# Alternative bounds-check and element-type forms for some of the indirect row gathers

A Trainium2 kernel in Tile, reviewed for correctness before it was run.

## The reference

~~~python
import numpy as np
import jax
import jax.numpy as jnp
def _softmax(x, axis=-1):
    return jax.nn.softmax(x, axis=axis)
def _gelu(x):
    return jax.nn.gelu(x, approximate=True)
def _silu(x):
    return jax.nn.silu(x)
def _sigmoid(x):
    return jax.nn.sigmoid(x)
def _layernorm(x, axis=-1, eps=1e-05):
    m = jnp.mean(x, axis=axis, keepdims=True)
    v = jnp.var(x, axis=axis, keepdims=True)
    return (x - m) / jnp.sqrt(v + eps)
def _scatter_add(tgt, idx, src, axis=0):
    return tgt.at[idx].add(src)
def _segment_sum(src, seg, n):
    return jax.ops.segment_sum(src, seg, n)
kernel_name = 'mk_gnn_preln_d1_gnn_r8_3d1fe4'
def setup_inputs(seed: int=0):
    np.random.seed(seed)
    _w = jnp.asarray
    def _rec_inputs():
        import jax
        import jax.numpy as jnp
        _gk = jax.random.key(seed)
        x = -0.0002117 + 1 * jax.random.normal(jax.random.fold_in(_gk, 1), (12500, 256), jnp.float32)
        src = jax.random.randint(jax.random.fold_in(_gk, 2), (200000,), 0, 12500, jnp.int32)
        dst = jax.random.randint(jax.random.fold_in(_gk, 3), (200000,), 0, 12500, jnp.int32)
        _o = jnp.argsort(dst, stable=True)
        src = src[_o]
        dst = dst[_o]
        return (x, src, dst)
    x, src, dst = _rec_inputs()
    def _L0_gnn_setup():
        import jax, jax.numpy as jnp
        import numpy as np
        N = 12500
        D = 256
        E = 37500
        BN_EPS = 1e-05
        def _batchnorm(x, gamma, beta):
            mean = jnp.mean(x, axis=0)
            var = jnp.var(x, axis=0)
            return (x - mean) * jax.lax.rsqrt(var + BN_EPS) * gamma + beta
        key = jax.random.key(seed)
        ks = jax.random.split(key, 8)
        h = jax.random.normal(ks[0], (N, D), dtype=jnp.float32)
        edge_index = jax.random.randint(ks[1], (2, E), 0, N, dtype=jnp.int64)
        W1 = jax.random.normal(ks[2], (D, 2 * D), dtype=jnp.float32) / np.sqrt(D)
        b1 = jnp.zeros((2 * D,), dtype=jnp.float32)
        g1 = jnp.ones((2 * D,), dtype=jnp.float32)
        bt1 = jnp.zeros((2 * D,), dtype=jnp.float32)
        W2 = jax.random.normal(ks[3], (2 * D, D), dtype=jnp.float32) / np.sqrt(2 * D)
        b2 = jnp.zeros((D,), dtype=jnp.float32)
        g2 = jnp.ones((D,), dtype=jnp.float32)
        bt2 = jnp.zeros((D,), dtype=jnp.float32)
        eps_gin = jnp.zeros((), dtype=jnp.float32)
        return {'h': h, 'edge_index': edge_index, 'W1': W1, 'b1': b1, 'g1': g1, 'bt1': bt1, 'W2': W2, 'b2': b2, 'g2': g2, 'bt2': bt2, 'eps_gin': eps_gin}
    _L0_gnn_all = _L0_gnn_setup()
    _L0_gnn_in = {k: v for k, v in _L0_gnn_all.items() if k in ('W1', 'b1', 'g1', 'bt1', 'W2', 'b2', 'g2', 'bt2', 'eps_gin')}
    del _L0_gnn_all
    return {'x': x, 'src': src, 'dst': dst, 'L0_gnn_W1': _L0_gnn_in['W1'], 'L0_gnn_b1': _L0_gnn_in['b1'], 'L0_gnn_g1': _L0_gnn_in['g1'], 'L0_gnn_bt1': _L0_gnn_in['bt1'], 'L0_gnn_W2': _L0_gnn_in['W2'], 'L0_gnn_b2': _L0_gnn_in['b2'], 'L0_gnn_g2': _L0_gnn_in['g2'], 'L0_gnn_bt2': _L0_gnn_in['bt2'], 'L0_gnn_eps_gin': _L0_gnn_in['eps_gin']}
def reference(x, src, dst, L0_gnn_W1, L0_gnn_b1, L0_gnn_g1, L0_gnn_bt1, L0_gnn_W2, L0_gnn_b2, L0_gnn_g2, L0_gnn_bt2, L0_gnn_eps_gin):
    import jax
    import jax.numpy as jnp
    def _L0_gnn_ref(h, edge_index, W1, b1, g1, bt1, W2, b2, g2, bt2, eps_gin):
        import jax, jax.numpy as jnp
        import numpy as np
        N = 12500
        D = 256
        E = 37500
        BN_EPS = 1e-05
        def _batchnorm(x, gamma, beta):
            mean = jnp.mean(x, axis=0)
            var = jnp.var(x, axis=0)
            return (x - mean) * jax.lax.rsqrt(var + BN_EPS) * gamma + beta
        src, dst = (edge_index[0], edge_index[1])
        agg = jax.ops.segment_sum(h[src], dst, num_segments=N)
        z = (1.0 + eps_gin) * h + agg
        t = jnp.dot(z, W1) + b1
        t = jax.nn.relu(_batchnorm(t, g1, bt1))
        conv_out = jnp.dot(t, W2) + b2
        out = jax.nn.relu(_batchnorm(conv_out + h, g2, bt2))
        return out
    edge_index = jnp.stack([src, dst])
    h = jnp.maximum(_layernorm(x, axis=-1), 0.0)
    x = x + _L0_gnn_ref(h, edge_index, L0_gnn_W1, L0_gnn_b1, L0_gnn_g1, L0_gnn_bt1, L0_gnn_W2, L0_gnn_b2, L0_gnn_g2, L0_gnn_bt2, L0_gnn_eps_gin)
    return x
_drawn_inputs = setup_inputs
def setup_inputs(seed=0):
    import zlib
    import numpy as np
    out = dict(_drawn_inputs(seed))
    spreads = {'L0_gnn_b1': (0.0, 0.8),
     'L0_gnn_g1': (1.0, 0.2),
     'L0_gnn_bt1': (0.0, 0.302),
     'L0_gnn_b2': (0.0, 0.8),
     'L0_gnn_g2': (1.0, 0.2),
     'L0_gnn_bt2': (0.0, 0.1)}
    factors = {}
    for name, (base, spread) in spreads.items():
        noise = np.random.default_rng([zlib.crc32(name.encode()), seed]).standard_normal(out[name].shape)
        drawn = base * np.exp(spread * noise) if base else spread * noise
        out[name] = jnp.asarray(drawn.astype(out[name].dtype))
    for name, factor in factors.items():
        out[name] = (out[name] * factor).astype(out[name].dtype)
    return out
~~~

## The kernel before

This version passed the check below.

Parts that the change does not touch are left out, as marked.

~~~python
from contextlib import ExitStack
import concourse.bass as bass
import concourse.tile as tile
from concourse import mybir
from concourse._compat import with_exitstack
F32 = mybir.dt.float32
I32 = mybir.dt.int32
U8 = mybir.dt.uint8
AF = mybir.ActivationFunctionType
OP = mybir.AluOpType
PSUM = bass.MemoryType.PSUM
DRAM = bass.MemoryType.DRAM
P = 128
R = 4
EPS = 1e-5
GT = 12
MARGIN = 64
AHEAD = 4
LEAD = 30
EARLY = 2
LOW = 8
LOADS = 16
SP_PACE = (9, 1)
ACT_PACE = (9, 1)
SPARE = 4
XIN = 10
XMORE = 4
SLICES = 8
COPIES = 2
GROUP = 4
GAHEAD = 3
CLOSE = 5
@with_exitstack
def kernel_body(
    ctx: ExitStack,
    tc: tile.TileContext,
    x: bass.AP,
    src: bass.AP,
    dst: bass.AP,
    w1: bass.AP,
    b1: bass.AP,
    g1: bass.AP,
    bt1: bass.AP,
    w2: bass.AP,
    b2: bass.AP,
    g2: bass.AP,
    bt2: bass.AP,
    eps_gin: bass.AP,
    out: bass.AP,
):
    nc = tc.nc
    N, D = x.shape
    E = src.shape[0]
    H = w1.shape[1]
    DC = D // P
    HC = H // P
    CH = P * R
    NCH = -(-N // CH)
    assert N % R == 0 and E // P >= LEAD * GT
    chunks = []
    for g in range(NCH):
        rows = min(CH, N - g * CH)
        chunks.append((g * CH, rows // R))
    NTILE = -(-E // P)
    full_tiles = E // P
    left = E - full_tiles * P
    NG = -(-NTILE // GT)
    assert max(LEAD, NCH) < NG - CLOSE
    STEP = -(-N * P * GT // E)
    WIDE = P + 2 * MARGIN
    NBLK = -(-max(NTILE, NG * GT) // P)
    PU = -(-max(NTILE, NG * GT) // NBLK)
    consts = ctx.enter_context(tc.tile_pool(name="consts", bufs=1))
    dram = ctx.enter_context(tc.tile_pool(name="dram", bufs=1, space=DRAM))
    h_tab = dram.tile([N, D], F32, name="h_tab")
    def move(eng, sb, table, g, store):
        n0, w = chunks[g]
        full = w - w % 16
        for p0, p1 in ((0, full), (full, w)):
            if p0 == p1:
                continue
            side = table[n0 + p0 * R : n0 + p1 * R, :].rearrange("(p c) d -> p c d", c=R)
            if store:
                eng.dma_start(side, sb[p0:p1])
            else:
                eng.dma_start(sb[p0:p1], side)
    jp = consts.tile([P, P], I32, name="jp")
    nc.gpsimd.iota(jp, pattern=[[1, P]], base=0, channel_multiplier=-1)
    ident = consts.tile([P, P], F32, name="ident")
    nc.vector.tensor_scalar(ident, jp, 0.0, None, op0=OP.is_equal)
    ones = consts.tile([P, 1], F32, name="ones")
    nc.vector.memset(ones, 1.0)
    epst = consts.tile([P, 1], F32, name="epst")
    nc.vector.memset(epst, EPS)
    srcT = consts.tile([P, NBLK * P], I32, name="srcT")
    dstT = consts.tile([P, NBLK * P], F32, name="dstT")
    shift = consts.tile([P, NG], F32, name="shift")
    base = consts.tile([P, NG], F32, name="base")
    flag = consts.tile([1, 1], I32, name="flag")
    col_i = consts.tile([P, WIDE], I32, name="col_i")
    row_i = consts.tile([P, 1], I32, name="row_i")
    srcE = consts.tile([P, EARLY * GT], I32, name="srcE")
    lands = [
        (consts.tile([P, LOW, D], F32, name=f"gta{k}"), consts.tile([P, GT - LOW, D], F32, name=f"gtb{k}"))
        for k in range(EARLY)
    ]
    early = [((0, LOW, a), (LOW, GT, b)) for a, b in lands]
    def slots(ga, t, n=1):
        for lo, hi, tile_ in ga:
            if lo <= t < hi:
                assert t + n <= hi
                return tile_[:, t - lo : t - lo + n, :]
    def slot(ga, t):
        return slots(ga, t)[:, 0, :]
    def relative(to):
        nc.vector.tensor_tensor(
            to[:, : NG * GT].rearrange("p (g t) -> p g t", t=GT),
            dstT[:, : NG * GT].rearrange("p (g t) -> p g t", t=GT),
            base.unsqueeze(2).to_broadcast([P, NG, GT]),
            op=OP.subtract,
        )
    gin = consts.tile([P, 1], F32, name="gin")
    gin1 = consts.tile([P, 1], F32, name="gin1")
    w1s = consts.tile([P, DC, H], F32, name="w1s")
    w2s = consts.tile([P, HC, D], F32, name="w2s")
    vec_list = [(b1, HC), (g1, HC), (bt1, HC), (b2, DC), (g2, DC), (bt2, DC)]
    VN = sum(n for _, n in vec_list)
    vrows = consts.tile([VN, P], F32, name="vrows")
    vcols = consts.tile([P, VN], F32, name="vcols")
# ... lines 130 to 135 left out
    with ExitStack() as es:
        raw = es.enter_context(tc.tile_pool(name="raw", bufs=1))
        ps_t = es.enter_context(tc.tile_pool(name="ps_t", bufs=3, space=PSUM))
        ps_v = es.enter_context(tc.tile_pool(name="ps_v", bufs=1, space=PSUM))
        PART = NBLK * P
# ... lines 141 to 143 left out
        ahead = raw.tile([EARLY * GT, P], I32, name="ahead")
        nc.sync.dma_start(ahead, src[: EARLY * GT * P].rearrange("(p e) -> p e", e=P))
        aheadf = raw.tile([EARLY * GT, P], F32, name="aheadf")
        nc.vector.tensor_copy(aheadf, ahead)
        pe = ps_v.tile([P, EARLY * GT], F32, name="pe")
        nc.tensor.transpose(pe, aheadf, ident[: EARLY * GT, : EARLY * GT])
        placed = nc.vector.tensor_copy(srcE, pe)
        with tc.issue_after(placed.ins):
            raws = {}
            for name, arr in (("d", dst), ("s", src)):
                raws[name] = ti = raw.tile([P, PART], I32, name="rawi_" + name)
# ... lines 155 to 160 left out
            if PU < P:
                nc.gpsimd.memset(dstT[:, PU * NBLK :], 0.0)
                nc.gpsimd.memset(srcT[:, PU * NBLK :], 0)
            for name, to in (("d", dstT), ("s", srcT)):
                tf = raw.tile([P, PART], F32, name="rawf_" + name)
                columns = to[:, : PU * NBLK].rearrange("p (q b) -> p b q", b=NBLK)
                for b0 in range(0, NBLK, 4):
                    m = min(4, NBLK - b0)
                    if name == "d":
                        nc.vector.tensor_copy(tf[:PU, b0 * P : (b0 + m) * P], raws[name][:PU, b0 * P : (b0 + m) * P])
                    else:
                        nc.scalar.copy(tf[:PU, b0 * P : (b0 + m) * P], raws[name][:PU, b0 * P : (b0 + m) * P])
                    pt = ps_t.tile([P, 4, P], F32, name="pt")
                    for b in range(m):
                        nc.tensor.transpose(pt[:, b, :PU], tf[:PU, (b0 + b) * P : (b0 + b + 1) * P], ident[:PU, :PU])
                    if name == "d":
                        nc.vector.tensor_copy(columns[:, b0 : b0 + m, :], pt[:, :m, :PU])
                    else:
                        nc.scalar.copy(columns[:, b0 : b0 + m, :], pt[:, :m, :PU])
        first = raw.tile([P, P], F32, name="first")
        nc.gpsimd.memset(first, 0.0)
        nc.gpsimd.memset(first[0:1, :], 1.0)
        pb = ps_v.tile([P, NG], F32, name="pb")
# ... lines 184 to 187 left out
        place = raw.tile([P, NG], I32, name="place")
# ... lines 189 to 191 left out
        for i in range(EARLY):
            for t in reversed(range(GT)):
                nc.gpsimd.indirect_dma_start(
                    out=slot(early[i], t), out_offset=None, in_=x,
                    in_offset=bass.IndirectOffsetOnAxis(ap=srcE[:, i * GT + t : i * GT + t + 1], axis=0),
                )
        nc.vector.tensor_sub(shift, pb, place)
        nc.vector.tensor_copy(base, pb)
        rel = raw.tile([P, NG * GT], F32, name="rel")
        relative(rel)
        below = raw.tile([P, NG * GT], F32, name="below")
        top = raw.tile([P, 3], F32, name="top")
        cnt = raw.tile([P, 6], F32, name="cnt")
        nc.vector.memset(cnt, 0.0)
        ends = raw.tile([P, 2], F32, name="ends")
        for k, end in enumerate((P, 2 * MARGIN + 1)):
            nc.vector.memset(ends[:, k : k + 1], float(1 - end))
        zero = raw.tile([P, 1], F32, name="zero")
        nc.vector.memset(zero, 0.0)
        checks = [(rel, 0, P, full_tiles, 0), (shift, 0, P, NG, 1)]
        if left:
            checks.append((rel, full_tiles, left, 1, 0))
        for k, (v, t0, rows, n, e) in enumerate(checks):
            nc.scalar.activation(
                below[:rows, :n], v[:rows, t0 : t0 + n], AF.Relu, bias=zero[:rows], scale=-1.0,
                accum_out=cnt[:rows, 2 * k : 2 * k + 1],
            )
            nc.vector.reduce_max(top[:rows, k : k + 1], v[:rows, t0 : t0 + n], axis=mybir.AxisListType.X)
            nc.vector.tensor_scalar(
                cnt[:rows, 2 * k + 1 : 2 * k + 2], top[:rows, k : k + 1], ends[:rows, e : e + 1], 0.0,
                op0=OP.add, op1=OP.max,
            )
        pc = ps_v.tile([P, 6], F32, name="pc")
        nc.tensor.matmul(pc[:1, :], lhsT=ones, rhs=cnt, start=True, stop=True)
        both = raw.tile([1, 6], F32, name="both")
        nc.vector.tensor_copy(both, pc[:1, :])
        some = raw.tile([1, 1], F32, name="some")
        nc.vector.reduce_sum(some, both, axis=mybir.AxisListType.X)
        nc.vector.tensor_scalar(flag, some, 1.0, None, op0=OP.min)
        nc.scalar.dma_start(
            gin, bass.AP(tensor=eps_gin.tensor, offset=eps_gin.offset, ap=[[0, P], [1, 1]])
        )
        at = 0
# ... lines 235 to 239 left out
        pv = ps_v.tile([P, VN], F32, name="pv")
        nc.tensor.transpose(pv, vrows, ident[:VN, :VN])
        nc.scalar.copy(vcols, pv)
        nc.vector.tensor_scalar(gin1, gin, 1.0, None, op0=OP.add)
    st1 = consts.tile([P, HC, NCH, 6], F32, name="st1")
    st2 = consts.tile([P, DC, NCH, 6], F32, name="st2")
    mv1 = consts.tile([P, HC, 2], F32, name="mv1")
    mv2 = consts.tile([P, DC, 2], F32, name="mv2")
    def norm(pool, st, mv, count, gamma, beta, bias, tag):
        for f in range(count):
            nc.vector.bn_aggr(mv[:, f, :], st[:, f].rearrange("p g s -> p (g s)"))
        sc = pool.tile([P, count], F32, name="sc" + tag)
        of = pool.tile([P, count], F32, name="of" + tag)
        sd = pool.tile([P, count], F32, name="sd" + tag)
        mean = pool.tile([P, count], F32, name="mean" + tag)
# ... lines 255 to 262 left out
    def layernorm(ln, xt, w, ht):
        st = ln.tile([P, R, 6], F32, name="st")
        mv = ln.tile([P, R, 2], F32, name="mv")
# ... lines 266 to 268 left out
        sd = ln.tile([P, R], F32, name="sd")
        nc.scalar.activation(sd[:w], mv[:w, :, 1], AF.Sqrt, bias=epst[:w])
        rs = ln.tile([P, R], F32, name="rs")
        nc.vector.reciprocal(rs[:w], sd[:w])
        nb = ln.tile([P, R], F32, name="nb")
# ... lines 274 to 280 left out
    def fast():
# ... lines 282 to 285 left out
        def pieces(g):
            whole = sum(rows == P for _, rows in parts[g])
            yield 0, whole, P
            for c, rows in parts[g][whole:]:
                yield c, c + 1, rows
        def carry(eng, sb, table, g, store):
            n0 = chunks[g][0]
            for c0, c1, rows in pieces(g):
                if c0 == c1:
                    continue
                side = table[n0 + c0 * P : n0 + (c1 - 1) * P + rows, :].rearrange("(c p) d -> p c d", p=rows)
                if store:
                    eng.dma_start(side, sb[:rows, c0:c1, :])
                else:
                    eng.dma_start(sb[:rows, c0:c1, :], side)
        with ExitStack() as fs:
            keep = fs.enter_context(tc.tile_pool(name="keep", bufs=1))
            h_cols = dram.tile([NCH, P, DC, CH], F32, name="h_cols")
            t_tab = dram.tile([NCH, P, HC, CH], F32, name="t_tab")
            with ExitStack() as es:
                ln = es.enter_context(tc.tile_pool(name="ln", bufs=2))
                gat = es.enter_context(tc.tile_pool(name="gat", bufs=AHEAD + 1 - EARLY))
                sel = es.enter_context(tc.tile_pool(name="sel", bufs=2))
                zcp = es.enter_context(tc.tile_pool(name="zc", bufs=4))
                tsp = es.enter_context(tc.tile_pool(name="ts", bufs=4))
                ps_i = es.enter_context(tc.tile_pool(name="ps_i", bufs=1, space=PSUM))
                ps_s = es.enter_context(tc.tile_pool(name="ps_s", bufs=3, space=PSUM))
                ps_z = es.enter_context(tc.tile_pool(name="ps_z", bufs=2, space=PSUM))
                ps_t = es.enter_context(tc.tile_pool(name="ps_t2", bufs=2, space=PSUM))
                es.enter_context(tc.manual_schedule())
                col = ps_i.tile([P, WIDE], F32, name="col")
                nc.vector.tensor_copy(col, col_i)
                row = keep.tile([P, 1], F32, name="row")
                nc.vector.tensor_copy(row, row_i)
                relative(dstT)
                nc.vector.tensor_scalar(shift, shift, row, None, op0=OP.add)
                def settle(v, pairs, rows, to, tag):
                    n = 2 * pairs
                    st = sel.tile([P, n, 3], F32, name="st" + tag)
# ... lines 325 to 330 left out
                    sd = sel.tile([P, n], F32, name="sd" + tag)
                    nc.scalar.activation(sd, st[:, :, 2], AF.Sqrt, bias=epst, scale=1.0 / D)
                    rs = sel.tile([P, n], F32, name="rs" + tag)
                    nc.vector.reciprocal(rs, sd)
                    nb = sel.tile([P, n], F32, name="nb" + tag)
                    nc.vector.scalar_tensor_tensor(nb, st[:, :, 1], -1.0, rs, op0=OP.mult, op1=OP.mult)
                    for c in reversed(range(rows)):
                        nc.scalar.activation(
                            slot(to, c), slot(v, c), AF.Relu, bias=nb[:, c : c + 1], scale=rs[:, c : c + 1]
                        )
                class Fetcher:
                    def __init__(self, eng, kind, table, pace, begin, end, slots, tag):
                        self.eng, self.kind, self.slots, self.tag, self.begin = eng, kind, slots, tag, begin
                        self.bytes = table.rearrange("n d -> (n d)").bitcast(U8)
                        self.over, self.per = pace
                        self.rows = P * len(slots)
# ... lines 347 to 353 left out
                    def numbers(self):
                        self.at = sel.tile([len(self.groups), self.rows], I32, name="at_" + self.tag, bufs=1)
# ... lines 356 to 360 left out
                    def offsets(self):
                        nc.vector.tensor_scalar(self.at, self.at, float(4 * D), None, op0=OP.mult)
                    def step(self, i):
                        upto = (i + 1 - self.begin) * self.rows * self.per // self.over
# ... lines 365 to 368 left out
                    def fetch(self, k, b):
                        g = self.groups[k]
                        if b == 0:
                            self.tiles[g] = sel.tile([P, len(self.slots), D], F32, name="one_" + self.tag, bufs=3)
                            self.sems[g] = tc.alloc_semaphore(f"rows_{self.tag}{k}")
                        _, at = nc.values_load_multi_w_load_instructions(
                            self.at[k : k + 1, b : b + LOADS], engines=[self.kind], min_val=0,
                            max_val=(N - 1) * 4 * D,
                            skip_runtime_bounds_check_because="node numbers are below N",
                        )
                        for q, v in enumerate(at, b):
                            d = self.eng.dma_start(
                                self.tiles[g][q % P : q % P + 1, q // P, :].bitcast(U8),
                                self.bytes[bass.ds(v, 4 * D)].rearrange("(o e) -> o e", o=1),
                            )
                            d.then_inc(self.sems[g], 16)
                            tc.no_tile_sem_insts.add(d.ins.name)
                            tc.add_to_no_dep_group(f"{self.tag}{g}", d.ins)
                    def use(self, eng, g):
                        wait = eng.wait_ge(self.sems.pop(g), 16 * self.rows)
                        tc.declare_fence(wait.ins, group=f"{self.tag}{g}")
                        return self.tiles.pop(g)
                sp, act = mybir.EngineType.SP, mybir.EngineType.Activation
                hf = Fetcher(nc.sync, sp, h_tab, SP_PACE, LEAD - AHEAD + 1, NG - 1, (0,), "s")
                af = Fetcher(nc.scalar, act, h_tab, ACT_PACE, LEAD - AHEAD + 1, NG - CLOSE, (1,), "a")
                def alone(i):
                    return {f.slots[0]: f for f in (hf, af) if i in f.groups}
                xts, hts, pcs = {}, {}, {}
                def x_chunk(g):
                    if g >= NCH:
                        return
                    n = chunks[g][1] * R
                    xts[g] = ln.tile([P, R, D], F32, name="xt", bufs=4)
                    if n < CH:
                        nc.vector.memset(xts[g], 0.0)
                    carry(nc.sync, xts[g], x, g, store=False)
                def h_chunk(g):
                    count = len(parts[g])
                    hts[g] = ln.tile([P, R, D], F32, name="ht", bufs=3)
                    settle(((0, R, xts.pop(g)),), -(-count // 2), count, ((0, R, hts[g]),), "c")
                    carry(nc.scalar, hts[g], h_tab, g, store=True)
                    x_chunk(g + 3)
                def turn(g):
                    ht = hts.pop(g)
                    pcs[g] = []
                    for d in range(DC):
                        ph = ps_t.tile([P, CH], F32, name="ph")
                        for c in range(len(parts[g])):
                            nc.tensor.transpose(
                                ph[:, c * P : (c + 1) * P], ht[:, c, d * P : (d + 1) * P], ident
                            )
                        pcs[g].append(ph)
                def turn_out(g):
                    n = chunks[g][1] * R
                    hc = ln.tile([P, DC, CH], F32, name="hc")
                    for d, ph in enumerate(pcs.pop(g)):
                        if d % 2:
                            nc.scalar.copy(hc[:, d, :n], ph[:, :n])
                        else:
                            nc.vector.tensor_copy(hc[:, d, :n], ph[:, :n])
                    nc.sync.dma_start(h_cols[g, :, :, :n], hc[:, :, :n])
                groups = [(t0, min(GT, NTILE - t0)) for t0 in range(0, NTILE, GT)]
                gathered = {i: early[i] for i in range(EARLY)}
                def gather(i):
                    t0, n = groups[i]
                    k = i % (AHEAD + 1)
                    ga = early[k] if k < EARLY else ((0, GT, gat.tile([P, GT, D], F32, name="gt")),)
                    for t in reversed(range(t0, t0 + n)):
                        if t - t0 in alone(i):
                            continue
                        rows = left if t == full_tiles else P
                        nc.gpsimd.indirect_dma_start(
                            out=slot(ga, t - t0)[:rows], out_offset=None, in_=x if i < LEAD else h_tab,
                            in_offset=bass.IndirectOffsetOnAxis(ap=srcT[:rows, t : t + 1], axis=0),
                        )
                    gathered[i] = ga
                def span(i):
                    return STEP * i - MARGIN, STEP * i - MARGIN + WIDE
                def reach(i):
                    lo, hi = span(i)
                    return range(max(lo, 0) // CH, -(-min(hi, N) // CH))
                zc, ohs, summed, zss, ats, placed, slices = {}, {}, {}, {}, {}, {}, {}
                def z_load(c):
                    n = chunks[c][1] * R
                    zc[c] = zcp.tile([P, DC, CH], F32, name="zc")
                    nc.sync.dma_start(zc[c][:, :, :n], h_cols[c, :, :, :n])
                def z_scale(c, own=False):
                    n = chunks[c][1] * R
                    if own:
                        nc.vector.tensor_scalar(zc[c][:, :, :n], zc[c][:, :, :n], gin1, None, op0=OP.mult)
                    else:
                        nc.scalar.activation(zc[c][:, :, :n], zc[c][:, :, :n], AF.Copy, scale=gin1)
                def edges(i):
                    t0, n = groups[i]
                    ohs[i] = sel.tile([P, GT, P], F32, name="oh", bufs=3)
                    nc.vector.tensor_tensor(
                        ohs[i][:, :n, :],
                        col[:, :P].unsqueeze(1).to_broadcast([P, n, P]),
                        dstT[:, t0 : t0 + n].unsqueeze(2).to_broadcast([P, n, P]),
                        op=OP.is_equal,
                    )
                def sums(i, among=()):
                    t0, n = groups[i]
                    ga, oh = gathered.pop(i), ohs.pop(i)
                    ps = ps_s.tile([P, D], F32, name="ps")
                    order = list(reversed(range(n)))
                    own = alone(i)
                    order.sort(key=lambda j: j in own)
                    at = {(k + 1) * n // (len(among) + 1): work for k, work in enumerate(among)}
                    for k, j in enumerate(order):
                        if k in at:
                            at[k]()
                        rows = left if t0 + j == full_tiles else P
                        fetched = own[j].use(nc.tensor, i)[:, 0, :] if j in own else slot(ga, j)
                        nc.tensor.matmul(
                            ps, lhsT=oh[:rows, j, :], rhs=fetched[:rows], start=(j == order[0]), stop=(j == order[-1])
                        )
                    summed[i] = ps
                def hold(i, copy=nc.scalar.copy):
                    zss[i] = sel.tile([P, D], F32, name="zs", bufs=3)
                    copy(zss[i], summed.pop(i))
                def spots(i):
                    ats[i] = sel.tile([P, WIDE], F32, name="at", bufs=3)
                    nc.vector.tensor_scalar(ats[i], col, shift[:, i : i + 1], None, op0=OP.is_equal)
                def put(i):
                    zs, at = zss.pop(i), ats.pop(i)
                    pz = ps_z.tile([P, DC, WIDE], F32, name="pz2")
                    for d in range(DC):
                        nc.tensor.matmul(
                            pz[:, d, :], lhsT=zs[:, d * P : (d + 1) * P], rhs=at, start=True, stop=True
                        )
                    placed[i] = pz
                def add(i):
                    lo, hi = span(i)
                    pz = placed.pop(i)
                    for c in reach(i):
                        a, b = max(lo, c * CH, 0), min(hi, (c + 1) * CH, N)
                        side = zc[c][:, :, a - c * CH : b - c * CH]
                        nc.vector.tensor_add(side, pz[:, :, a - lo : b - lo], side)
                def slice_of(c, f):
                    n = chunks[c][1] * R
                    ph = ps_t.tile([P, CH], F32, name="ph")
# ... lines 511 to 518 left out
                def take(c, f, copy=nc.scalar.copy):
# ... lines 520 to 522 left out
                    ts = tsp.tile([P, CH], F32, name="ts")
# ... lines 524 to 536 left out
                for c in range(NCH):
                    k = min(max(first(c) + 1, c + 2), NG - CLOSE - 1)
                    loads.setdefault(k, []).append(c)
                    scales.setdefault(min(max(first(c) + 3, c + 3), NG - CLOSE), []).append(c)
                    assert c + 1 < k <= first(c) + 4 and c < LEAD - AHEAD
                added = whole = 0
                for i in range(NG - CLOSE):
# ... lines 544 to 552 left out
                    while added <= i - 4:
                        add(added)
                        added += 1
                    copy = nc.vector.tensor_copy if i > af.begin else nc.scalar.copy
                    for c, f in taken:
                        take(c, f, copy)
# ... lines 559 to 562 left out
                    if i < NCH:
                        h_chunk(i)
                    if i + 1 < LEAD:
                        settle(gathered[i + 1], GT // 2, GT, gathered[i + 1], "g")
                    for c in scales.get(i, ()):
# ... lines 568 to 624 left out
            late = fs.enter_context(tc.tile_pool(name="late", bufs=1, reuse_waits="tile"))
            yT = [late.tile([P, DC, w * R], F32, name=f"yT{g}") for g, (_, w) in enumerate(chunks)]
            xin = fs.enter_context(tc.tile_pool(name="xin", bufs=XIN, reuse_waits="tile"))
            xrs = {}
            def rows_in(flat, at=0, c=R):
                return flat[:, at : at + c * D].rearrange("p (c d) -> p c d", d=D)
            def by_four(eng, sb, table, g, store):
                if len(parts[g]) < R:
                    carry(eng, sb, table, g, store)
                    return
                side = table[chunks[g][0] : chunks[g][0] + CH, :].rearrange("(p c) d -> p c d", c=R)
                if store:
                    eng.dma_start(side, sb)
                else:
                    eng.dma_start(sb, side)
            fs.enter_context(tc.manual_schedule())
            with tc.tile_pool(name="tin", bufs=SLICES, side="right", reuse_waits="tile") as tin, tc.tile_pool(
                name="ps_y", bufs=4, space=PSUM
            ) as ps_y:
                tis = {}
                def t_load(g):
                    n = chunks[g][1] * R
                    for f in range(HC):
                        tis[g, f] = tin.tile([P, CH], F32, name="ti")
# ... lines 649 to 651 left out
                def x_load(eng, g, place):
                    xrs[g] = place
                    by_four(eng, place, x, g, store=False)
                places = [xin.tile([P, R, D], F32, name="xr") for _ in range(XIN)]
                places += [lands[k][1] for k in range(EARLY)]
                places += [lands[k][0][:, c : c + R, :] for k in range(EARLY) for c in range(0, LOW, R)]
                places += [rows_in(dstT), rows_in(srcT.bitcast(F32)), rows_in(w1s.rearrange("p a b -> p (a b)"))]
                soon = [(NCH - 1, rows_in(dstT, R * D, len(parts[NCH - 1])))]
                soon = [*enumerate(places)] + soon
# ... lines 661 to 664 left out
                for g in range(NCH):
# ... lines 666 to 675 left out
                    pys = [ps_y.tile([P, CH], F32, name="py") for _ in range(DC)]
# ... lines 677 to 691 left out
            with tc.tile_pool(name="xmore", bufs=XMORE, side="right", reuse_waits="tile") as xmore, tc.tile_pool(
                name="ps_o", bufs=3, space=PSUM
            ) as ps_o:
                got = len(xrs) - 1
                assert got + XMORE + 1 == NCH - 1
                for g in range(got, got + XMORE):
                    x_load(nc.sync, g, xmore.tile([P, R, D], F32, name="xr"))
                x_load(nc.sync, NCH - 2, rows_in(w2s.rearrange("p a b -> p (a b)")))
                for g in range(NCH):
# ... lines 701 to 705 left out
                    po = ps_o.tile([P, R, D], F32, name="po")
                    full = len(parts[g]) == R
                    for c, rows in parts[g]:
                        for d in range(DC):
                            if full:
                                nodes = yT[g][:, d, :].rearrange("p (q c) -> p c q", c=R)[:, c, :]
                            else:
                                nodes = yT[g][:, d, c * P : c * P + rows]
                            nc.tensor.transpose(po[:rows, c, d * P : (d + 1) * P], nodes, ident)
# ... lines 715 to 718 left out
    def general():
        NT = -(-(N + P + 1) // P) * P
        agg = [dram.tile([NT, D], F32, name=f"agg{k}") for k in range(COPIES)]
        with ExitStack() as gs_:
            keep = gs_.enter_context(tc.tile_pool(name="gkeep", bufs=1))
            lower = keep.tile([P, P], F32, name="lower")
            nc.vector.tensor_scalar(lower, jp, 0.0, None, op0=OP.is_le)
            spare_i = keep.tile([P, 1], I32, name="spare_i")
            nc.gpsimd.iota(spare_i, pattern=[[0, 1]], base=N, channel_multiplier=1)
            spare = keep.tile([P, 1], F32, name="spare")
            nc.vector.tensor_copy(spare, spare_i)
            awayT = keep.tile([P, NBLK * P], F32, name="awayT")
            if left:
                full = keep.tile([P, 1], F32, name="full")
# ... lines 733 to 736 left out
            with tc.tile_pool(name="gln", bufs=3) as ln, tc.tile_pool(name="zer", bufs=1) as zp:
                ZW = 10 * D
                zeros = zp.tile([P, ZW], F32, name="zeros")
# ... lines 740 to 751 left out
                for g in range(NCH):
                    w = chunks[g][1]
                    xt = ln.tile([P, R, D], F32, name="gxt")
                    move(nc.sync, xt, x, g, store=False)
                    ht = ln.tile([P, R, D], F32, name="ght")
                    layernorm(ln, xt, w, ht)
                    move(nc.sync, ht, h_tab, g, store=True)
                    hg = ln.tile([P, R, D], F32, name="hg")
                    nc.scalar.activation(hg[:w], ht[:w], AF.Copy, scale=gin1[:w])
                    move(nc.scalar, hg, agg[0], g, store=True)
            with ExitStack() as es:
                ps_row = es.enter_context(tc.tile_pool(name="ps_row", bufs=2, space=PSUM))
                ps_sum = es.enter_context(tc.tile_pool(name="ps_sum", bufs=4, space=PSUM))
                gat = es.enter_context(tc.tile_pool(name="ggat", bufs=(GAHEAD + 2) * GROUP))
                sel = es.enter_context(tc.tile_pool(name="gsel", bufs=3))
                acc = es.enter_context(tc.tile_pool(name="acc", bufs=4))
# ... lines 768 to 770 left out
                def gather(i):
                    t0, n = groups[i]
                    gs = []
                    for t in range(t0, t0 + n):
                        gt = gat.tile([P, D], F32, name="ggt")
                        nc.gpsimd.indirect_dma_start(
                            out=gt, out_offset=None, in_=h_tab,
                            in_offset=bass.IndirectOffsetOnAxis(ap=srcT[:, t : t + 1], axis=0),
                        )
                        gs.append(gt)
                    gathered[i] = gs
                def add_up(i):
                    q, n = groups[i]
                    row = ps_row.tile([P, GROUP, P], F32, name="row")
# ... lines 785 to 788 left out
                    same = sel.tile([P, GROUP, P], F32, name="same")
                    cnt = sel.tile([P, GROUP], F32, name="gcnt")
# ... lines 791 to 795 left out
                    shift = sel.tile([P, GROUP], F32, name="shift")
# ... lines 797 to 799 left out
                    idx = sel.tile([P, GROUP], I32, name="idx", bufs=4)
# ... lines 801 to 803 left out
                    for j0 in range(0, n, 2):
                        m = min(2, n - j0)
                        ps = ps_sum.tile([P, 2, D], F32, name="ps")
# ... lines 807 to 810 left out
                        sm = acc.tile([P, 2, D], F32, name="sm")
                        nc.scalar.copy(sm[:, :m, :], ps[:, :m, :])
                        sums += [sm[:, j, :] for j in range(m)]
                    for j in range(n):
                        nc.gpsimd.indirect_dma_start(
                            out=agg[j % COPIES],
                            out_offset=bass.IndirectOffsetOnAxis(ap=idx[:, j : j + 1], axis=0),
                            in_=sums[j], in_offset=None, compute_op=OP.add,
                        )
                for i in range(min(GAHEAD, len(groups))):
# ... lines 821 to 825 left out
            zT = [keep.tile([P, DC, w * R], F32, name=f"zT{g}") for g, (_, w) in enumerate(chunks)]
            with tc.tile_pool(name="zin", bufs=3) as zin, tc.tile_pool(
                name="gps_z", bufs=2, space=PSUM
            ) as ps_z, tc.tile_pool(name="gps_h", bufs=4, space=PSUM) as ps_h:
                for g in range(NCH):
# ... lines 831 to 833 left out
                    for k in range(COPIES):
                        zt = zin.tile([P, R, D], F32, name=f"zin{k}")
                        move(nc.sync, zt, agg[k], g, store=False)
                        parts.append(zt)
                    for k in range(1, COPIES):
                        nc.vector.tensor_add(parts[0][:w], parts[0][:w], parts[k][:w])
                    pz = ps_z.tile([P, DC, CH], F32, name="gpz")
# ... lines 841 to 847 left out
                    for f in range(HC):
                        ph = ps_h.tile([P, CH], F32, name="gph")
# ... lines 850 to 856 left out
            with tc.tile_pool(name="hin", bufs=3) as hin, tc.tile_pool(name="gtsb", bufs=2) as tsb, tc.tile_pool(
                name="ps_h2", bufs=4, space=PSUM
            ) as ps_h, tc.tile_pool(name="gps_y", bufs=4, space=PSUM) as ps_y:
                for g in range(NCH):
                    w = chunks[g][1]
                    n = w * R
                    hh = hin.tile([P, R, D], F32, name="hh")
                    move(nc.sync, hh, h_tab, g, store=False)
                    tT = tsb.tile([P, HC, CH], F32, name="gtT")
                    for f in range(HC):
                        ph = ps_h.tile([P, CH], F32, name="ph2")
# ... lines 868 to 875 left out
                    for d in range(DC):
                        py = ps_y.tile([P, CH], F32, name="gpy")
                        for f in range(HC):
                            nc.tensor.matmul(
                                py[:, :n], lhsT=w2s[:, f, d * P : (d + 1) * P], rhs=tT[:, f, :n],
                                start=(f == 0), stop=False,
                            )
                        for c in range(R):
                            nc.tensor.matmul(
                                py[:, c * w : (c + 1) * w], lhsT=hh[:w, c, d * P : (d + 1) * P],
                                rhs=ident[:w, :w], start=False, stop=(c == R - 1),
                            )
                        nc.vector.tensor_copy(zT[g][:, d, :], py[:, :n])
                        nc.vector.bn_stats(st2[:, d, g, :], zT[g][:, d, :])
            sc2, of2 = norm(keep, st2, mv2, DC, g2c, bt2c, b2c, "g2")
            with tc.tile_pool(name="gxin", bufs=4) as xin, tc.tile_pool(name="gysb", bufs=3) as ysb, tc.tile_pool(
                name="gps_o", bufs=3, space=PSUM
            ) as ps_o:
                for g in range(NCH):
                    w = chunks[g][1]
                    n = w * R
                    xt = xin.tile([P, R, D], F32, name="gxr")
                    move(nc.sync, xt, x, g, store=False)
                    yr = ysb.tile([P, DC, CH], F32, name="gyr")
                    for d in range(DC):
# ... lines 901 to 903 left out
                    po = ps_o.tile([P, R, D], F32, name="gpo")
# ... lines 905 to 909 left out
                    ot = ysb.tile([P, R, D], F32, name="got")
# ... lines 911 to 917 left out
_INS = [
# ... lines 919 to 921 left out
def kernel(**inputs):
# ... lines 923 to 926 left out
    from concourse.bass_utils import run_bass_kernel_spmd as _run
    nc = _bacc.Bacc("TRN2", target_bir_lowering=False, num_devices=1)
    arrays, args = {}, []
    for name in _INS:
# ... lines 931 to 934 left out
        args.append(nc.dram_tensor(f"in_{name}_dram", a.shape, _mybir.dt.from_np(a.dtype), kind="ExternalInput").ap())
    shape = tuple(inputs["x"].shape)
    args.append(nc.dram_tensor("out_0_dram", shape, _mybir.dt.float32, kind="ExternalOutput").ap())
# ... lines 938 to 942 left out
~~~

## The change

The edge gather on the GpSimd queue is issued in several equivalent forms, chosen per group through the table `FORMS`. Two groups carry a bounds check that skips bad rows, and two carry one that treats a bad row as an error. Two groups move the rows as int32 and two as bytes. Every form is to fetch the same 1 KiB node rows into the same landing tiles, so that the forms can be compared inside one otherwise unchanged kernel.

~~~diff
--- before.py
+++ after.py
@@ -14,8 +14,9 @@
 R = 4
 EPS = 1e-5
 GT = 12
 MARGIN = 64
+FORMS = {40: "skip", 41: "skip", 50: "stop", 51: "stop", 60: I32, 61: I32, 80: U8, 81: U8}
 AHEAD = 4
 LEAD = 30
 EARLY = 2
 LOW = 8
@@ -436,11 +437,20 @@
                     for t in reversed(range(t0, t0 + n)):
                         if t - t0 in alone(i):
                             continue
                         rows = left if t == full_tiles else P
+                        to, table, more = slot(ga, t - t0)[:rows], x if i < LEAD else h_tab, {}
+                        if i in FORMS:
+                            kind = FORMS[i]
+                            if kind == "skip":
+                                more = dict(bounds_check=N - 1, oob_is_err=False)
+                            elif kind == "stop":
+                                more = dict(bounds_check=N - 1)
+                            else:
+                                to, table = to.bitcast(kind), table.bitcast(kind)
                         nc.gpsimd.indirect_dma_start(
-                            out=slot(ga, t - t0)[:rows], out_offset=None, in_=x if i < LEAD else h_tab,
-                            in_offset=bass.IndirectOffsetOnAxis(ap=srcT[:rows, t : t + 1], axis=0),
+                            out=to, out_offset=None, in_=table,
+                            in_offset=bass.IndirectOffsetOnAxis(ap=srcT[:rows, t : t + 1], axis=0), **more,
                         )
                     gathered[i] = ga
                 def span(i):
                     return STEP * i - MARGIN, STEP * i - MARGIN + WIDE
~~~

## The check

The check is the build for the chip, then a run in the instruction-level simulator with its race detector on. The run must end, and the outputs must be finite and agree with the reference within bounds. The ways it can end:

A. it passes
B. a data race: two accesses to the same memory (SBUF, PSUM or DRAM) that nothing orders, a PSUM bank conflict among them
C. a semaphore race: a wait that different increments can meet, or an increment or clear that is not ordered with a wait and can change what the wait sees
D. deadlock or hang: instructions wait on each other for ever, whether the build finds the cycle, the simulator stops, or the run times out
E. NaN or inf turns up in an output or on the way
F. wrong values: finite, but they differ from the reference by more than the check allows
G. a read of memory that was never written or still holds another tile's data, or an access out of bounds
H. the build refuses the kernel: no space, an operand or instruction that the hardware rules do not allow, or a check of the builder such as low-precision accumulation
I. the chip stops the program with an error

## The review, before the run

**What changes.** Only `gather(i)` in the fast path changes, and only for groups 40, 41, 50, 51, 60, 61, 80 and 81. Other groups have `more = {}` and issue the old call. With E = 200000, NTILE is 1563 and NG is 131. Group 81 ends at tile 984, so all eight groups are full, `rows` is P, and the partial last tile is never involved. All are at or above `LEAD`, so `table` is always `h_tab`.

**Byte form, the least trusted place.** `to.bitcast(U8)` turns a [128, 256] float32 view, contiguous in its last dimension, into [128, 1024]. `table.bitcast(U8)` turns [12500, 256] into [12500, 1024].
- With `axis=0` the row stride becomes 1024 one-byte elements, again 1024 bytes, provided that the builder takes it from the recast shape.
- A stride left at 256 would fetch wrong rows. Nothing shown suggests that, because the view passed as `in_` carries the new shape.
- The largest offset is 12499 × 1024 = 12,798,976, below 2^24 and far below 2^31.
- `Fetcher` already moves rows of `h_tab` with `.bitcast(U8)` on both sides, in the version that passed. That path is a direct DMA on other queues, so the indirect form with bytes is new.

**Int32 form.** The element size is the same, so shape, stride and offset stay the same. Both sides are recast together, so no cast takes place and float bits pass through unchanged.

**Bounds forms.** `bounds_check=N - 1` is 12499. The node numbers are drawn from 0 to 12499, so an inclusive limit on the row index rejects nothing.
- If the limit were exclusive or counted in elements, the skip form would leave old rows and the error form would stop. The choice of `N - 1` fits an inclusive index.
- The skip form could matter if the destination had never been written. Here 40, 41, 50 and 51 modulo `AHEAD + 1` = 5 give 0 or 1, so `ga = early[k] if k < EARLY` picks the permanent `lands` tiles. Earlier groups have written those.
- The bound may need a register on GpSimd. At most 48 calls carry one and the value is a constant. The builder's handling of it is not visible, which leaves a small build risk.

**Landing tiles.** Group 40 rewrites `early[0]`, last read by the matmuls of `sums(35)`. The destination is a recast view of the same tile, so the tracked write-after-read still orders the two. `Fetcher` destinations and `rows_in(srcT.bitcast(F32))` already rely on recast views being tracked. The later use of `lands` as `xr` places follows the matmul reads, as before.

**Source table.** The stores to `h_tab` come from `h_chunk(i)` for i < NCH = 25. Group 30 already gathers from `h_tab` on the same GpSimd queue. Its waits on the stores come before groups 40 to 81 in program order.

**Counts.** The number of gathers per group is unchanged, and the `continue` for `alone(i)` still precedes the new code. Slots 0 and 1, where fetched separately, are read through `own[j].use`. The hand-made semaphores with `16 * self.rows` are not touched. Completion of the gathers remains the framework's work.

**Hardware rules.** The Trainium skill's "DMA: Bandwidth & Descriptors" sends indirect DMAs to GpSimd, and that engine still issues them. Each row is one contiguous 1 KiB run, above the 512-byte line-rate floor given there. No destination is named twice within one DMA.

**Other checks.**
- The line `to, table, more = slot(...)[:rows], x if i < LEAD else h_tab, {}` parses as three values.
- `I32` and `U8` are defined above `FORMS`.
- `to`, `table` and `kind` are local to `gather`, so no outer name is overwritten.
- The index column `srcT[:rows, t : t + 1]` stays int32.
- PSUM banks, one-hot matrices, matmul flags and numerics are unchanged, because the same bytes land in the same places.

Chances: A 83%, B 2%, C 1%, D 1%, E 1%, F 3%, G 2%, H 6%, I 1%.

Forecast: A.

## The result

The version passed the check. It also gave the right result on a Trainium2 chip.

## An earlier try

An earlier version of this change produced NaN or inf:

~~~text
NonfiniteError: h_tab_60 has 63 nan elements, 0.09613037109375% of the runs that the gather moves
~~~

From that version to this one:

~~~diff
--- before.py
+++ after.py
@@ -9,19 +9,19 @@
 AF = mybir.ActivationFunctionType
 OP = mybir.AluOpType
 PSUM = bass.MemoryType.PSUM
 DRAM = bass.MemoryType.DRAM
 P = 128
 R = 4
 EPS = 1e-5
 GT = 12
 MARGIN = 64
-FORMS = {40: "skip", 41: "skip", 50: "stop", 51: "stop", 60: I32, 61: I32, 70: mybir.dt.bfloat16, 71: mybir.dt.bfloat16, 80: U8, 81: U8}
+FORMS = {40: "skip", 41: "skip", 50: "stop", 51: "stop", 60: I32, 61: I32, 80: U8, 81: U8}
 AHEAD = 4
 LEAD = 30
 EARLY = 2
 LOW = 8
 LOADS = 16
 SP_PACE = (9, 1)
 ACT_PACE = (9, 1)
 SPARE = 4
 XIN = 10
~~~

## Which parts matter

Each of these was run through the same check:

- the change without its part at lines 440 to 442 (from `nc.gpsimd.indirect_dma_start(`) of the kernel before: passed the check

## Why

The eight listed groups move the same bytes from the same rows into the same tiles as the old call. Only the view and the bounds arguments differ.

**Element type.** The line `to, table = to.bitcast(kind), table.bitcast(kind)` recasts both ends together.
- As int32, a row stays 256 elements of 4 bytes. As bytes it becomes 1024 elements of 1 byte. Both are 1024 bytes.
- Recasting only `to` in an int32 group would leave unequal types on the two sides. The Trainium skill's "DMA: Bandwidth & Descriptors" says that unequal types make a DMA cast, which GpSimd DMAs may do. The matmul would then read integer patterns as floats. Not run.
- A row step left at 256 in the byte groups would fetch from a quarter of the right address. Each group covers about 12500 × 1536 / 200000 = 96 nodes, so groups 80 and 81 would directly disturb up to about 192 output rows. The pass speaks against this, though the check's bounds are not shown.

**The earlier try.** It had two more groups, 70 and 71, with bfloat16 as the kind, and it stopped on 63 NaN elements.
- 63 elements at 0.09613037109375 % means a total of 65536. That is 128 rows × 512 two-byte elements, exactly one gather seen as bfloat16.
- The upper half of each float is a finite bfloat16. The lower half is mantissa bits, and such a half has an exponent field of all ones about once in 256.
- `h_tab` holds rows after a ReLU, so about half of the 32768 floats are zero. That leaves 16384 / 256 = 64 bad halves, of which about one in 128 is an infinity. The expected NaN count is about 63.5, against 63 reported.
- The count fits sound bytes that the finiteness check judged under the type of the access. Integer views have no NaN, so dropping the bfloat16 entries removed the failure. The 60 in `h_tab_60` does not identify group 60, which moves int32.

**Landing tiles.** All eight group numbers give 0 or 1 modulo `AHEAD + 1` = 5. All of them therefore land in `early[k]`, the permanent `lands` tiles. The recast destination is a view of the same tile, so its reuse stays ordered behind the matmuls that read the previous group there. The race detector found nothing. Had a recast view escaped dependency tracking, group 60's gather could have overwritten rows that `sums(55)` still needed.

**Bounds.** `bounds_check=N - 1` is 12499, the largest node number. A limit compared with element offsets (row × 256) would reject every row above 48. The skip form would then leave old rows in place and the other form would report an error. The pass rules that out.

**The part left out.** With the old call restored at lines 440 to 442, no entry of `FORMS` reaches a gather. That run passed too, as expected, since it is the old gather. Together with the full version's pass, it shows that the forms and the old call agree within the check.

**Not settled.** The four bounded groups hold at most 4 × 12 × 128 = 6144 indices, so node 12499 is expected at most about 0.49 times among them. There is at most about a 39 % chance that it appears at all, so an inclusive limit is not proved. No out-of-range index exists, so neither rejecting behaviour was exercised. Whether a bfloat16 gather would land correctly on a chip was not run.

## On a chip

A simulator pass alone leaves open whether the chip's descriptor generation treats bounded and recast gathers as the simulator does. The reported Trainium2 run gave the right result, which closes that for these inputs. What the chip does with a rejected index rests on nothing shown, since no index here is out of range.

## The review in hindsight

The forecast was right. The deciding step was the byte account: "Both sides are recast together, so no cast takes place", with the row step staying at 1024 bytes, backed by the existing byte moves of `h_tab` in `Fetcher`.

There are two real gaps. The review judged recast types by bytes alone and never asked whether a finiteness check reads a DMA's elements under the recast type. The count in the earlier try points to that. This was harmless here only because `I32` and `U8` have no NaN patterns.

The review was right that an inclusive limit "rejects nothing", but it wrote that an exclusive limit would leave old rows and stop the error form without counting how often row 12499 could occur in the four bounded groups. The expected number is at most about one half, so neither the inputs nor the pass test that edge well. The note that 40, 41, 50 and 51 land in `lands` is true but narrow, since all eight groups do. The review also calls group 40's destination a recast view, but group 40 carries a bound and is not recast; the first recast group on `early[0]` is 60.

## What to carry to other kernels

When a copy is recast to another element type, check that both ends are recast together and that the row step in bytes is unchanged. Check also whether the new type can read sound bytes as NaN: float32 data seen as bfloat16 can trip a finiteness check on its low halves, while integer views have no NaN to find. For a bounds check, count how often the inputs reach the limit before taking a pass as proof of where the limit lies.
